# A change to a kernel

A Trainium2 kernel in raw Bass. Each change is traced through the code before it is run; then its result is given, and at the end why.

## The inputs

From the reference program:

~~~python
kernel_name = 'mk_metaformer_d1_conv_nchw256_0f2dba'
_drawn_inputs = setup_inputs
def setup_inputs(seed: int = 0):
    np.random.seed(seed)
    _w = jnp.asarray
    def _rec_inputs():
        import jax
        import jax.numpy as jnp
        _gk = jax.random.key(seed)
        x = -0.0009896 + 1 * jax.random.normal(jax.random.fold_in(_gk, 1), (2, 256, 56, 56), jnp.float32)
        return x
    x = _rec_inputs()
    def _L0_conv_setup():
        import jax, jax.numpy as jnp
        import numpy as np
        K = 7
        NH = 8
        def _window_start(L, k):
            i = jnp.arange(L)
            return jnp.clip(i - k // 2, 0, L - k)
        key = jax.random.key(seed)
        ks = jax.random.split(key, 5)
        B, C, H, W = (2, 256, 56, 56)
        return {'x': jax.random.normal(ks[0], (B, C, H, W), dtype=jnp.float32), 'w_qkv': jax.random.normal(ks[1], (3 * C, C), dtype=jnp.float32) * 0.02, 'b_qkv': jnp.zeros((3 * C,), dtype=jnp.float32), 'rpb': jax.random.normal(ks[2], (NH, 2 * K - 1, 2 * K - 1), dtype=jnp.float32) * 0.02, 'w_proj': jax.random.normal(ks[3], (C, C), dtype=jnp.float32) * 0.02, 'b_proj': jnp.zeros((C,), dtype=jnp.float32)}
    _L0_conv_all = _L0_conv_setup()
    _L0_conv_in = {k: v for k, v in _L0_conv_all.items() if k in ('w_qkv', 'b_qkv', 'rpb', 'w_proj', 'b_proj', )}
    del _L0_conv_all
    def _L0_ffn_setup():
        import jax, jax.numpy as jnp
        import numpy as np
        TOP_K = 2
        key = jax.random.key(seed)
        ks = jax.random.split(key, 4)
        B, L, D, H, E = (8, 4096, 256, 1024, 8)
        s = 0.02
        return {'x': jax.random.normal(ks[0], (B, L, D), jnp.float32), 'Wg': jax.random.normal(ks[1], (D, E), jnp.float32) * s, 'bg': jnp.zeros((E,), jnp.float32), 'W1': jax.random.normal(ks[2], (E, D, H), jnp.float32) * s, 'b1': jnp.zeros((E, H), jnp.float32), 'W2': jax.random.normal(ks[3], (E, H, D), jnp.float32) * s, 'b2': jnp.zeros((E, D), jnp.float32)}
    _L0_ffn_all = _L0_ffn_setup()
    _L0_ffn_in = {k: v for k, v in _L0_ffn_all.items() if k in ('Wg', 'bg', 'W1', 'b1', 'W2', 'b2', )}
    del _L0_ffn_all
    return {
        "x": x,
        "L0_conv_w_qkv": _L0_conv_in["w_qkv"],
        "L0_conv_b_qkv": _L0_conv_in["b_qkv"],
        "L0_conv_rpb": _L0_conv_in["rpb"],
        "L0_conv_w_proj": _L0_conv_in["w_proj"],
        "L0_conv_b_proj": _L0_conv_in["b_proj"],
        "L0_ffn_Wg": _L0_ffn_in["Wg"],
        "L0_ffn_bg": _L0_ffn_in["bg"],
        "L0_ffn_W1": _L0_ffn_in["W1"],
        "L0_ffn_b1": _L0_ffn_in["b1"],
        "L0_ffn_W2": _L0_ffn_in["W2"],
        "L0_ffn_b2": _L0_ffn_in["b2"],
    }
def setup_inputs(seed=0):
    import zlib
    import numpy as np
    out = dict(_drawn_inputs(seed))
    spreads = {'L0_conv_b_qkv': (0.0, 0.1),
     'L0_conv_b_proj': (0.0, 0.1),
     'L0_ffn_bg': (0.0, 0.1),
     'L0_ffn_b1': (0.0, 0.307),
     'L0_ffn_b2': (0.0, 0.1)}
    factors = {'L0_conv_w_qkv': 3.096, 'L0_conv_rpb': 28.237}
    for name, (base, spread) in spreads.items():
        noise = np.random.default_rng([zlib.crc32(name.encode()), seed]).standard_normal(out[name].shape)
        drawn = base * np.exp(spread * noise) if base else spread * noise
        out[name] = jnp.asarray(drawn.astype(out[name].dtype))
    for name, factor in factors.items():
        out[name] = (out[name] * factor).astype(out[name].dtype)
    return out
~~~

## The kernel

This version passes the check below. Parts that the changes do not touch are left out, as marked.

~~~python
import concourse.bass as bass
from concourse import mybir
from contextlib import ExitStack
F32 = mybir.dt.float32
F16 = mybir.dt.float16
BF16 = mybir.dt.bfloat16
I32 = mybir.dt.int32
U32 = mybir.dt.uint32
ALU = mybir.AluOpType
ACT = mybir.ActivationFunctionType
AX = mybir.AxisListType
B, C, H, W = 2, 256, 56, 56
TOKENS = B * H * W
KC = C // 128
NH, HD, WIN = 8, 32, 7
HALF = WIN // 2
QR, QC = 8, 14
QT = QR * QC
KR, KCOL = QR + WIN - 1, QC + WIN - 1
KEYS = KR * KCOL
BANDS = H // QR
# ... lines 22 to 25 left out
TILES = TOKENS // QT
KCHUNK = [(0, 5), (5, 5), (10, 4)]
CK = 5 * KCOL
# ... lines 29 to 34 left out
HC = FH // 128
# ... lines 36 to 41 left out
WSCALE = 64.0
# ... lines 43 to 50 left out
    act.activation(hi, w_in, ACT.Copy, scale=WSCALE)
    return act.activation(w_in, w_in, ACT.Copy, scale=WSCALE)
def stage_a(nc, x, wqkv, bqk, bv, rpb, w1, ident, rpb_pad, rpb_cols, qk_hi, qk_lo, v_rows, bias, w1s):
    with ExitStack() as c:
        def sb(name, shape, dt):
            return c.enter_context(nc.sbuf_tensor(name, shape, dt))
        def sem(name):
            return c.enter_context(nc.semaphore(name))
# ... lines 59 to 76 left out
        v_sb = sb("a_v", [QT, 2, TPG, NH, 2, HD], F16)
        w1_in = sb("a_w1_in", [128, 2, WCH], F32)
        pad = sb("a_pad", [NH, PAD_R, PAD_C], F32)
        ps_t = c.enter_context(nc.psum_tensor("a_ps_t", [128, KC, 512], F32))
        ps_q = c.enter_context(nc.psum_tensor("a_ps_q", [128, 4, 512], F32))
        ps_v = c.enter_context(nc.psum_tensor("a_ps_v", [128, 2, 512], F32))
        consts = sem("a_consts")
        ident_in = sem("a_ident_in")
# ... lines 85 to 93 left out
        t_ok = sem("a_t_ok")
        hi_ok = sem("a_hi_ok")
# ... lines 96 to 119 left out
        with nc.Block() as block:
            @block.sync
            def _(sp):
# ... lines 123 to 128 left out
                def step(s, tok, e, left):
# ... lines 130 to 134 left out
                    if e is not None:
                        load_w1(s, e)
                    sp.wait_ge(qk_out, s + 1)
                    sp.dma_start(qk_hi[:, :, bass.ds(tok, BAND)], o_hi[:, s]).then_inc(stored_hi[s], 16)
                    sp.dma_start(qk_lo[:, :, bass.ds(tok, BAND)], o_lo[:, s]).then_inc(stored_lo[s], 16)
                    sp.wait_ge(v_out, s + 1)
                    sp.dma_start(v_rows[bass.ds(tok, BAND), :].rearrange("(t p) c -> p t c", p=QT),
                                 v_sb[:, s].rearrange("p t h a d -> p t (h a d)")).then_inc(stored_v[s], 16)
                load(0, 0)
                sp.dma_start(id_a[:, :], ident).then_inc(ident_in, 16)
# ... lines 145 to 157 left out
                with sp.Fori(0, GROUPS // 2 - 2) as i:
# ... lines 159 to 168 left out
            @block.vector
            def _(dve):
# ... lines 171 to 184 left out
                def scale(s):
# ... lines 186 to 190 left out
                    for t in range(TPG):
                        last = dve.tensor_scalar(xn[:, s, t, :], xg[:, s, t, :], st2[:, s, t, 0:1], rs[:, s, t:t + 1],
                                                 ALU.subtract, ALU.mult)
                    last.then_inc(xn_ok, 1)
                def low_half(s):
                    dve.wait_ge(hi_ok, 1)
                    dve.sem_inc(hi_ok, -1)
                    dve.tensor_tensor(xt_lo[:, s], ps_t[:, :, 0:BAND], xt_hi[:, s], ALU.subtract).then_inc(xt_ok, 1)
                def step(s, last):
# ... lines 200 to 203 left out
                    for m in range(4):
                        dve.wait_ge(qh_ok, m + 1)
                        b = b_qk[:, m:m + 1]
                        if m < 2:
                            for t in range(COLS):
                                low = dve.scalar_tensor_tensor(
# ... lines 210 to 212 left out
                                    ALU.add, ALU.subtract)
                        else:
                            low = dve.scalar_tensor_tensor(o_lo[:, s, m, :], ps_q[:, m, 0:BAND], b, o_hi[:, s, m, :],
                                                           ALU.add, ALU.subtract)
# ... lines 217 to 222 left out
                    if not last:
                        low_half(1 - s)
# ... lines 225 to 243 left out
                dve.tensor_tensor(w_lo[:, :, :], w_f[:, :, :], w_hi[:, :, :], ALU.subtract).then_inc(w_ok, 1)
                low_half(0)
                with dve.Fori(0, GROUPS // 2 - 1):
# ... lines 247 to 252 left out
            @block.scalar
            def _(act):
# ... lines 255 to 257 left out
                def roots(s):
                    act.wait_ge(var_ok, 1)
                    act.sem_inc(var_ok, -1)
                    act.activation(sd[:, s, :], st2[:, s, :, 1], ACT.Sqrt, bias=eps[:, :]).then_inc(sd_ok, 1)
                def high_half(s):
                    act.wait_ge(t_ok, 1)
                    act.sem_inc(t_ok, -1)
                    act.copy(xt_hi[:, s], ps_t[:, :, 0:BAND]).then_inc(hi_ok, 1)
# ... lines 266 to 269 left out
                def step(s, e, last):
# ... lines 271 to 274 left out
                    for m in range(4):
                        act.wait_ge(q_ok, m + 1)
                        act.activation(by_tile(o_hi, s, m), by_row(ps_q[:, m, 0:BAND]), ACT.Identity,
                                       bias=b_qk[:, m:m + 1]).then_inc(qh_ok, 1)
# ... lines 279 to 286 left out
                    act.copy(v_sb[:, s, :, :, 0, :], v_f[:, s].rearrange("p t (h d) -> p t h d", h=NH)
# ... lines 288 to 293 left out
                with act.Fori(0, GROUPS // 2 - 1) as i:
# ... lines 295 to 301 left out
            @block.gpsimd
            def _(pool):
                def split_w1(s, e, first):
                    pool.wait_ge(w1_hi, 1)
                    pool.sem_inc(w1_hi, -1)
                    for a, b in ((0, 128), (128, WCH)):
                        low = pool.tensor_tensor(w1_part(1, e, s)[:, a:b], w1_in[:, s, a:b], w1_part(0, e, s)[:, a:b],
                                                 ALU.subtract)
                        if a == 0 and not first:
# ... lines 311 to 323 left out
                for i in range(QR):
                    pool.dma_start(bias[i * QC:(i + 1) * QC], rpb_cols[:, :, QR - 1 - i:QR - 1 - i + BIAS_R, :]
                                   ).then_inc(pad_in, 16)
                with pool.Fori(0, GROUPS // 2) as i:
                    for s in range(2):
                        pool.wait_ge(vh_ok, 1)
                        pool.sem_inc(vh_ok, -1)
                        pool.tensor_tensor(v_sb[:, s, :, :, 1, :], v_f[:, s].rearrange("p t (h d) -> p t h d", h=NH),
                                           v_sb[:, s, :, :, 0, :], ALU.subtract).then_inc(v_out, 1)
                        split_w1(s, i + 1, False)
                pool.wait_ge(pad_in, 32 + 16 * QC + 16 * QR)
            @block.tensor
            def _(pe):
                pe.wait_ge(ident_in, 16)
                parts = ((w_hi, xt_hi), (w_hi, xt_lo), (w_lo, xt_hi))
                def transposes(s):
# ... lines 340 to 345 left out
                    last.then_inc(t_ok, 1)
# ... lines 347 to 363 left out
                                           xx[:, s, k, t * QT:(t + 1) * QT], w[:, k, 2 * C:3 * C],
                                           start=n == 0, stop=n == 3 * KC - 1)
                        if t % 2:
                            mm.then_inc(v_ok, 1)
                transposes(0)
                pe.wait_ge(w_ok, 1)
                with pe.Fori(0, GROUPS // 2 - 1):
                    for s in range(2):
# ... lines 372 to 396 stand in the diff
        band_in = [sem(f"b_band_in{i}") for i in range(2)]
        v_in = [sem(f"b_v_in{i}") for i in range(4)]
        clear = sem("b_clear")
        s_ok = sem("b_s_ok")
        m_ok = sem("b_m_ok")
# ... lines 402 to 411 stand in the diff
        qk_used = sem("b_qk_used")
        stored = [sem(f"b_stored{i}") for i in range(2)]
        grid = attn.rearrange("(b h w) c -> b h w c", b=B, h=H)
# ... lines 415 to 429 stand in the diff
                def load_band(s, r, r0):
                    cls = 0 if isinstance(r, int) and r == 0 else (2 if isinstance(r, int) and r == BANDS - 1 else 1)
                    q0 = s * H * W + r * BAND
                    k0 = s * H * W + r0 * W
                    for part, src in enumerate((qk_hi, qk_hi, qk_lo)):
                        for m in range(2):
                            sp.dma_start(q_st[32 * part:32 * part + 32, s, 4 * m:4 * m + 4, :],
                                         src[:, m, bass.ds(q0, BAND)].rearrange("(h d) n -> d h n", d=HD)
                                         ).then_inc(band_in[s], 16)
                    for part, src in enumerate((qk_hi, qk_lo, qk_hi)):
# ... lines 440 to 443 left out
                    sp.dma_start(k_st[96:128, s], k_mask[cls].rearrange("p (a n) -> p a n", a=1
                                                                      ).to_broadcast([32, NH, KR * W])
                                 ).then_inc(band_in[s], 16)
                def load_v(s, t, r0):
                    for j, (a, n) in enumerate(KCHUNK):
                        sp.dma_start(v_st[0:n * KCOL, t, j, :],
                                     v_grid[s, bass.ds(r0 + a, n), key_col(t):key_col(t) + KCOL, :]
                                     ).then_inc(v_in[t], 16)
                def pair(r, r0, r_next, r0_next):
                    for s in range(2):
                        for t in range(COLS):
# ... lines 455 to 460 left out
                            elif r_next is not None:
                                load_v(0, t, r0_next)
                            if r_next is not None and t == COLS - 2:
                                sp.wait_ge(qk_used, s + 1)
                                load_band(s, r_next, r0_next)
                    if r_next is not None:
# ... lines 467 to 473 left out
                with sp.Fori(1, BANDS - 2) as r:
                    pair(r, r * QR - HALF, r + 1, (r + 1) * QR - HALF)
                pair(BANDS - 2, (BANDS - 2) * QR - HALF, BANDS - 1, H - KR)
                pair(BANDS - 1, H - KR, None, None)
            @block.tensor
            def _(pe):
                pe.wait_ge(ident_in, 16)
                pe.wait_ge(clear, 1)
                pe.wait_ge(q_mask_in, 32)
                def scores(j):
                    s, t, h = j // (COLS * NH), j // NH % COLS, j % NH
                    if j % (COLS * NH) == 0:
                        pe.wait_ge(band_in[s], 13 * 16)
                        pe.sem_inc(band_in[s], -13 * 16)
                    q = q_st[:, s, h, t * QT:(t + 1) * QT]
                    k = k_st[:, s, h, :].rearrange("p (r w) -> p r w", w=W)[:, :, key_col(t):key_col(t) + KCOL]
                    mm = pe.matmul(ps_s[0:QT, j % 4, 0:KEYS], q, k, start=True, stop=True).then_inc(s_ok, 1)
                    if j % (COLS * NH) == COLS * NH - 1:
# ... lines 492 to 503 stand in the diff
                    if h == 0:
                        pe.wait_ge(v_in[t], 48)
                        pe.sem_inc(v_in[t], -48)
                    terms = [(m, half, part) for m in range(3) for half, part in ((0, 0), (0, 1), (1, 0))]
                    for i, (m, half, part) in enumerate(terms):
                        keys, at = KCHUNK[m][1] * KCOL, (2 * h + part) * HD
                        last = pe.matmul(ps_o[:, n % 2, h * HD:(h + 1) * HD], pt_sb[0:keys, j % 4, 3 * half + m, :],
                                         v_st[0:keys, t, m, at:at + HD], start=i == 0, stop=i == len(terms) - 1)
                        if i == 0 and signal is not None:
                            last.then_inc(signal, 1)
# ... lines 514 to 532 stand in the diff
                            values(va, qk_used if band_done is not None else None)
                    for q, n in used.items():
                        pe.sem_inc(q, -n)
                pair(True, False)
                with pe.Fori(1, BANDS - 1):
                    pair(False, False)
                pair(False, True)
# ... lines 540 to 546 stand in the diff
                    n, h, t = j // NH, j % NH, j // NH % COLS
# ... lines 548 to 569 stand in the diff
                        dve.sem_inc(stored[n % 2], -16)
                        take(norm)
                        dve.tensor_tensor(o_sb[:, n % 2, :].rearrange("p (h d) -> p h d", h=NH),
                                          ps_o[0:QT, n % 2, 0:C].rearrange("p (h d) -> p h d", h=NH),
# ... lines 574 to 587 stand in the diff
                        done = earlier(k, NH + V_LAG, first)
                        if done is not None and done % NH == 0 and done < NHT:
                            normalise(done // NH)
                    used[s_ok] = NHT
                    for q, n in used.items():
                        dve.sem_inc(q, -n)
                pair(row_offset(0), True, False)
                with dve.Fori(1, BANDS - 1):
                    pair(row_offset(1), False, False)
                pair(row_offset(BANDS - 1), False, True)
                for s in range(2):
                    dve.wait_ge(stored[s], 16)
            @block.scalar
            def _(act):
# ... lines 602 to 634 stand in the diff
            return c.enter_context(nc.sbuf_tensor(name, shape, dt))
        def sem(name):
            return c.enter_context(nc.semaphore(name))
        id_c = sb("c_ident", [128, 128], F32)
        w_p = sb("c_w_p", [128, KC, C], F32)
        w_g = sb("c_w_g", [128, KC, E], F32)
        b_p = sb("c_b_p", [QT, C], F32)
        b_g = sb("c_b_g", [QT, E], F32)
# ... lines 643 to 647 left out
        xs = sb("c_xs", [QT, 2, TPG, 2, C], F16)
# ... lines 649 to 654 left out
        ps_a = c.enter_context(nc.psum_tensor("c_ps_a", [128, KC, 512], F32))
        ps_p = c.enter_context(nc.psum_tensor("c_ps_p", [128, 2, 512], F32))
        ps_x = c.enter_context(nc.psum_tensor("c_ps_x", [128, KC, 512], F32))
        ps_g = c.enter_context(nc.psum_tensor("c_ps_g", [128, 2, 512], F32))
# ... lines 659 to 667 left out
        p_ok = sem("c_p_ok")
# ... lines 669 to 674 left out
        hi_ok = sem("c_hi_ok")
# ... lines 676 to 681 left out
        with nc.Block() as block:
            @block.sync
            def _(sp):
                def load(s, tok):
                    sp.dma_start(a_sb[:, s], rows(attn, tok)).then_inc(a_in[s], 16)
                    sp.dma_start(x_sb[:, s], rows(x, tok)).then_inc(x_in[s], 16)
                def step(s, tok, last):
                    sp.wait_ge(out_ok, s + 1)
                    sp.dma_start(rows(x1_dram, tok), x1[:, s]).then_inc(st_x1[s], 16)
                    sp.dma_start(rows(xs_dram, tok), xs[:, s].rearrange("p t a c -> p t (a c)")).then_inc(st_xs[s], 16)
                    if not last:
                        load(s, tok + 2 * BAND)
                load(0, 0)
                for dst, src in ((w_p[:, :, :], wproj), (w_g[:, :, :], wg), (id_c[:, :], ident)):
                    sp.dma_start(dst, src).then_inc(w_in, 16)
                sp.dma_start(b_p[:, :], bproj.to_broadcast([QT, C])).then_inc(bp_in, 16)
                sp.dma_start(b_g[:, :], bg.to_broadcast([QT, E])).then_inc(bg_in, 16)
                load(1, BAND)
                with sp.Fori(0, GROUPS // 2 - 1) as i:
                    for s in range(2):
                        step(s, (2 * i + s) * BAND, False)
                    sp.sem_inc(out_ok, -2)
                for s in range(2):
                    step(s, (GROUPS - 2 + s) * BAND, True)
            @block.tensor
            def _(pe):
# ... lines 708 to 718 left out
                def project():
                    pe.wait_ge(a_ev, 1)
                    pe.sem_inc(a_ev, -1)
                    for t in range(TPG):
                        for k in range(KC):
                            last = pe.matmul(ps_p[0:QT, t // 2, (t % 2) * C:(t % 2 + 1) * C],
                                             at[:, k, t * QT:(t + 1) * QT], w_p[:, k, :], start=k == 0, stop=k == KC - 1)
                    last.then_inc(p_ok, 1)
# ... lines 727 to 747 left out
                with pe.Fori(0, GROUPS // 2 - 1):
# ... lines 749 to 752 left out
            @block.scalar
            def _(act):
                for s in range(2):
                    act.sem_inc(st_xs[s], 16)
                act.wait_ge(eps_ok, 1)
                def take(dst, src, ready, done):
                    act.wait_ge(ready, 1)
                    act.sem_inc(ready, -1)
                    act.copy(dst, src).then_inc(done, 1)
                def roots(s):
                    act.wait_ge(var_ok, 1)
                    act.sem_inc(var_ok, -1)
                    act.activation(sd[:, s, :], st2[:, s, :, 1], ACT.Sqrt, bias=eps[:, :]).then_inc(sd_ok, 1)
                def high_half(s):
                    act.wait_ge(st_xs[s], 16)
                    act.sem_inc(st_xs[s], -16)
                    act.copy(xs[:, s, :, 0, :], xn[:, s]).then_inc(hi_ok, 1)
                def step(s, last):
                    if not last:
                        take(at[:, :, :], ps_a[:, :, 0:BAND], a_tr, a_ev)
                    take(xt[:, :, :], ps_x[:, :, 0:BAND], x_tr, x_ev)
                    high_half(s)
                    if not last:
                        roots(1 - s)
                take(at[:, :, :], ps_a[:, :, 0:BAND], a_tr, a_ev)
                roots(0)
                with act.Fori(0, GROUPS // 2 - 1):
                    for s in range(2):
                        step(s, False)
                step(0, False)
                step(1, True)
                for s in range(2):
                    act.wait_ge(st_xs[s], 16)
            @block.gpsimd
            def _(pool):
                pool.wait_ge(bp_in, 16)
                def add_bias(s):
                    pool.wait_ge(x_in[s], 16)
                    pool.sem_inc(x_in[s], -16)
                    pool.tensor_tensor(x_sb[:, s], x_sb[:, s], b_p[:, :].rearrange("p (a c) -> p a c", a=1
                                                                                 ).to_broadcast([QT, TPG, C]), ALU.add
                                       ).then_inc(xb_ok, 1)
                def low_half(s):
                    pool.wait_ge(hi_ok, 1)
                    pool.sem_inc(hi_ok, -1)
                    pool.tensor_tensor(xs[:, s, :, 1, :], xn[:, s], xs[:, s, :, 0, :], ALU.subtract).then_inc(out_ok, 1)
                add_bias(0)
                with pool.Fori(0, GROUPS // 2 - 1):
                    for s in range(2):
                        add_bias(1 - s)
                        low_half(s)
                add_bias(1)
                low_half(0)
                low_half(1)
            @block.vector
            def _(dve):
# ... lines 809 to 812 left out
                def residual_and_norm(s):
# ... lines 814 to 817 left out
                    dve.wait_ge(p_ok, 1)
                    dve.sem_inc(p_ok, -1)
                    dve.tensor_tensor(x1[:, s].rearrange("p (b t) c -> p b (t c)", b=2), ps_p[0:QT, :, :],
# ... lines 821 to 834 left out
                    for t in range(TPG):
                        last = dve.tensor_scalar(xn[:, s, t, :], x1[:, s, t, :], st2[:, s, t, 0:1], rs[:, s, t:t + 1],
                                                 ALU.subtract, ALU.mult)
# ... lines 838 to 845 left out
                with dve.Fori(0, GROUPS // 2 - 1) as i:
# ... lines 847 to 854 left out
def stage_d(nc, logits, consts_f, tri, iota_hi, iota_lo, w2, gates, tok_idx, dst_idx, tile_expert, w2s):
    with ExitStack() as c:
        def sb(name, shape, dt):
            return c.enter_context(nc.sbuf_tensor(name, shape, dt))
        def sem(name):
            return c.enter_context(nc.semaphore(name))
# ... lines 861 to 882 left out
        slot_i = sb("d_slot_i", [QT, BLOCKS], I32)
        part_i = sb("d_part_i", [QT, 2, BLOCKS], I32)
# ... lines 885 to 890 left out
        ps = c.enter_context(nc.psum_tensor("d_ps", [128, 4, 512], F32))
        ps_i = c.enter_context(nc.psum_tensor("d_ps_i", [128, 512], F32))
# ... lines 893 to 915 left out
        with nc.Block() as block:
            @block.sync
            def _(sp):
                sp.dma_start(cf[:, :], consts_f).then_inc(c_in, 16)
                sp.dma_start(i_hi[:, :], iota_hi).then_inc(c_in, 16)
                sp.dma_start(i_lo[:, :], iota_lo).then_inc(c_in, 16)
                sp.dma_start(tri_sb[:, :, :], tri).then_inc(tri_in, 16)
                def load_w2(s, e):
                    sp.dma_start(w_in[:, s], w2[:, bass.ds(e, 1), s * WCH:(s + 1) * WCH
                                                ].rearrange("p a n -> p (a n)")).then_inc(w_ld[s], 16)
                for s in range(2):
                    load_w2(s, 0)
                with sp.Fori(0, E - 1) as e:
                    for s in range(2):
                        sp.wait_ge(w_free, s + 1)
                        load_w2(s, e + 1)
                    sp.sem_inc(w_free, -2)
            @block.vector
            def _(dve):
# ... lines 935 to 955 left out
                dve.tensor_tensor(diff[:, :], top[:, 1, :], top[:, 0, :], ALU.subtract).then_inc(diff_ok, 1)
# ... lines 957 to 976 left out
                for k in range(2):
                    half = upto[:, k * TILES:(k + 1) * TILES, :]
# ... lines 979 to 1013 left out
            def _(act):
                act.wait_ge(diff_ok, 1)
                act.activation(ex[:, :], diff[:, :], ACT.Exp).then_inc(ex_ok, 1)
                with act.Fori(0, E) as e:
                    for s in range(2):
                        act.wait_ge(w_ld[s], 16)
                        act.sem_inc(w_ld[s], -16)
                        split_on_act(act, w_in[:, s], w2_part(0, e, s)).then_inc(w_hi, 1)
            @block.gpsimd
            def _(pool):
                with pool.Fori(0, E) as e:
                    for s in range(2):
                        pool.wait_ge(w_hi, 1)
                        pool.sem_inc(w_hi, -1)
                        pool.tensor_tensor(w2_part(1, e, s), w_in[:, s], w2_part(0, e, s), ALU.subtract
                                           ).then_inc(w_free, 1)
            @block.tensor
            def _(pe):
                pe.wait_ge(tri_in, 16)
                pe.wait_ge(hot_ok, 1)
                for n in range(2):
                    for k in range(2):
                        last = pe.matmul(ps[0:QT, 2 * n + k, 0:TILES * E], tri_sb[:, n, :],
                                         hot_b[:, k * TILES:(k + 1) * TILES, :].rearrange("p t e -> p (t e)"),
                                         start=True, stop=True)
                last.then_inc(cnt_ok, 1)
                def block_product(j, first, final):
                    pe.wait_ge(pair_ok, j + 1)
                    pe.matmul(ps_i[:, 0:HALVES], b_hot[:, j, :], a_hot[:, j, :], start=first, stop=final
                              ).then_inc(pair_used, 1)
                for j in range(4):
                    block_product(j, j == 0, False)
                pe.sem_inc(pair_ok, -4)
                with pe.Fori(1, BLOCKS // 4 - 1):
                    for j in range(4):
                        block_product(j, False, False)
                    pe.sem_inc(pair_ok, -4)
                for j in range(4):
                    block_product(j, False, j == 3)
# ... lines 1053 to 1062 left out
def stage_e(nc, xs_dram, y_dram, w1s, w2s, b1, b2, ident16, tok_idx, dst_idx, tile_expert):
    with ExitStack() as c:
        def sb(name, shape, dt):
            return c.enter_context(nc.sbuf_tensor(name, shape, dt))
        def sem(name):
            return c.enter_context(nc.semaphore(name))
        U = 4
        id_e = sb("e_ident", [128, 128], F16)
        b1_sb = sb("e_b1", [128, E * HC], F32)
        b2_sb = sb("e_b2", [128, E, C], F32)
        xg = sb("e_xg", [128, U, 2, 2 * C], F16)
        xt = sb("e_xt", [128, 2, 2, 4, 128], F16)
        gf = sb("e_gf", [128, 4, ST], F32)
        g_hi = sb("e_g_hi", [128, 2, HC, ST], F16)
        g_lo = sb("e_g_lo", [128, 2, HC, ST], F16)
        y_sb = sb("e_y", [128, 2, 2, C], F32)
        gi = sb("e_gi", [128, U, 2], I32)
        si = sb("e_si", [128, 2, 2], I32)
        ps_x = c.enter_context(nc.psum_tensor("e_ps_x", [128, 2 * 4 * 128], F16))
        ps_h = c.enter_context(nc.psum_tensor("e_ps_h", [128, 4, 512], F32))
        ps_y = c.enter_context(nc.psum_tensor("e_ps_y", [128, 2, 512], F32))
# ... lines 1084 to 1092 left out
        hi_ok = sem("e_hi_ok")
# ... lines 1094 to 1097 left out
        with nc.Block() as block:
            @block.sync
            def _(sp):
                sp.dma_start(id_e[:, :], ident16).then_inc(id_in, 16)
                sp.dma_start(b1_sb[:, :], b1).then_inc(b1_in, 16)
                sp.dma_start(b2_sb[:, :, :].rearrange("p e c -> p (e c)"), b2.to_broadcast([128, E * C])
                             ).then_inc(b2_in, 16)
            @block.gpsimd
            def _(pool):
# ... lines 1107 to 1128 left out
                with pool.Fori(0, NT // U - 1) as i:
# ... lines 1130 to 1134 left out
            @block.tensor
            def _(pe):
# ... lines 1137 to 1144 left out
                def up(m, e, first):
# ... lines 1146 to 1148 left out
                    for hc in range(HC):
                        if not first or hc >= 4:
                            pe.wait_ge(gs_ok, hc - 3 + (0 if first else HC))
# ... lines 1152 to 1160 left out
                    if not first:
# ... lines 1162 to 1179 left out
                with pe.Fori(0, NT // U - 1) as i:
# ... lines 1181 to 1193 left out
            @block.scalar
            def _(act):
                act.wait_ge(b1_in, 16)
                with act.Fori(0, NT // 2) as i:
                    for j in range(2):
                        e = act.value_load(tile_expert[0:1, bass.ds(2 * i + j, 1)], min_val=0, max_val=E - 1)
                        for hc in range(HC):
                            act.wait_ge(h_ok, j * HC + hc + 1)
                            act.activation(gf[:, hc % 4, :], ps_h[:, hc % 4, 0:ST], ACT.Gelu,
                                           bias=b1_sb[:, bass.ds(e * HC + hc, 1)], scale=1.0 / WSCALE).then_inc(g_ok, 1)
                    act.sem_inc(h_ok, -2 * HC)
            @block.vector
            def _(dve):
                dve.wait_ge(b2_in, 16)
                def take_x(s):
                    dve.wait_ge(x_tr, 1)
                    dve.sem_inc(x_tr, -1)
                    dve.tensor_copy(xt[:, s].rearrange("p h q n -> p (h q n)").bitcast(I32), ps_x[:, :].bitcast(I32)
                                    ).then_inc(xt_ok, 1)
                def split(s):
                    for hc in range(HC):
                        dve.wait_ge(g_ok, hc + 1)
                        dve.tensor_copy(g_hi[:, s, hc, :], gf[:, hc % 4, :]).then_inc(hi_ok, 1)
                        dve.wait_ge(hi_ok, hc + 1)
                        dve.tensor_tensor(g_lo[:, s, hc, :], gf[:, hc % 4, :], g_hi[:, s, hc, :], ALU.subtract
                                          ).then_inc(gs_ok, 1)
                    dve.sem_inc(g_ok, -HC)
                    dve.sem_inc(hi_ok, -HC)
                def take_y(s, n, scatters):
                    e = dve.value_load(tile_expert[0:1, bass.ds(n, 1)], min_val=0, max_val=E - 1)
                    if scatters is not None:
# ... lines 1225 to 1237 left out
                with dve.Fori(1, NT // 2 - 1) as i:
# ... lines 1239 to 1247 left out
def stage_f(nc, x1_dram, y_dram, gates, out):
    with ExitStack() as c:
        def sb(name, shape, dt):
            return c.enter_context(nc.sbuf_tensor(name, shape, dt))
        def sem(name):
            return c.enter_context(nc.semaphore(name))
# ... lines 1254 to 1261 left out
        used = sem("f_used")
        def rows(t, tok):
            return t[bass.ds(tok, BAND), :].rearrange("(t p) c -> p t c", p=QT)
        with nc.Block() as block:
            @block.sync
            def _(sp):
                def load(s, tok):
                    sp.dma_start(x1[:, s], rows(x1_dram, tok)).then_inc(in_ok[s], 16)
                    for k in range(2):
                        sp.dma_start(y[:, s, k], rows(y_dram, tok + k * TOKENS)).then_inc(in_ok[s], 16)
                for s in range(U):
                    load(s, s * BAND)
                with sp.Fori(0, GROUPS // U - 1) as i:
                    for s in range(U):
                        sp.wait_ge(used, s + 1)
                        sp.dma_start(rows(out, (U * i + s) * BAND), o[:, s]).then_inc(stored[s], 16)
                        load(s, (U * i + s + U) * BAND)
                    sp.sem_inc(used, -U)
                for s in range(U):
                    sp.wait_ge(used, s + 1)
                    sp.dma_start(rows(out, (GROUPS - U + s) * BAND), o[:, s]).then_inc(stored[s], 16)
            @block.vector
            def _(dve):
                for s in range(U):
                    dve.sem_inc(stored[s], 16)
                with dve.Fori(0, GROUPS // U) as i:
                    for s in range(U):
                        dve.wait_ge(in_ok[s], 48)
                        dve.sem_inc(in_ok[s], -48)
                        dve.wait_ge(stored[s], 16)
                        dve.sem_inc(stored[s], -16)
                        for k, (dst, src, done) in enumerate(((t1, x1, half_ok), (o, t1, used))):
                            for t in range(TPG):
                                last = dve.scalar_tensor_tensor(dst[:, s, t, :], y[:, s, k, t, :],
                                                                gates[:, k, bass.ds((U * i + s) * TPG + t, 1)],
                                                                src[:, s, t, :], ALU.mult, ALU.add)
                            last.then_inc(done, 1)
                            if k == 0:
                                dve.wait_ge(half_ok, 1)
                                dve.sem_inc(half_ok, -1)
                for s in range(U):
                    dve.wait_ge(stored[s], 16)
# ... lines 1304 to 1306 left out
def masks():
# ... lines 1308 to 1314 left out
    for cls, r in enumerate((0, 1, BANDS - 1)):
# ... lines 1316 to 1323 left out
def program(nc, t, out):
    def scratch(name, shape, dt):
        return nc.dram_tensor(name, shape, dt, kind="Internal").ap()
    qk_hi = scratch("qk_hi", [128, 4, TOKENS], F16)
    qk_lo = scratch("qk_lo", [128, 4, TOKENS], F16)
    v_rows = scratch("v_rows", [TOKENS, 2 * C], F16)
    rpb_pad = scratch("rpb_pad", [NH, PAD_R, PAD_C], F32)
    rpb_cols = scratch("rpb_cols", [QC, NH, PAD_R, BIAS_C], F32)
    attn = scratch("attn", [TOKENS, C], F32)
    x1 = scratch("x1", [TOKENS, C], F32)
    xs = scratch("xs", [TOKENS, 2 * C], F16)
    y = scratch("y", [CHOICES + SLOTS, C], F32)
    with ExitStack() as c:
        w1s = c.enter_context(nc.sbuf_tensor("w1s", [128, E, 2, EW], F16))
# ... lines 1338 to 1344 stand in the diff
        tok_idx = c.enter_context(nc.sbuf_tensor("tok_idx", [128, HALVES], I32))
        dst_idx = c.enter_context(nc.sbuf_tensor("dst_idx", [128, HALVES], I32))
        tile_expert = c.enter_context(nc.sbuf_tensor("tile_expert", [1, NT], I32))
        stage_c(nc, t["x"], attn, t["wproj"], t["bproj"], t["wg"], t["bg"], t["ident"], x1, xs, logits)
        stage_d(nc, logits, t["consts"], t["tri"], t["iota_hi"], t["iota_lo"], t["w2"], gates, tok_idx, dst_idx,
                tile_expert, w2s)
        stage_e(nc, xs, y, w1s, w2s, t["b1"], t["b2"], t["ident16"], tok_idx, dst_idx, tile_expert)
        stage_f(nc, x1, y, gates, out)
def kernel(**inputs):
# ... lines 1354 to 1357 left out
    q_mask, k_mask = masks()
    consts, tri = routing_constants()
    arrays = {
# ... lines 1361 to 1373 left out
        "ident": np.eye(128, dtype=np.float32),
        "ident16": np.eye(128, dtype=np.float16),
        "q_mask": q_mask,
        "k_mask": k_mask,
# ... lines 1378 to 1390 left out
~~~

## The check

Each version is built for the chip and then run in the instruction-level simulator with its race detector on. The run must end, and the outputs must be finite and agree with the reference within bounds. A version can fail by a data race, a semaphore race, a deadlock, NaN or inf, wrong values, a read of memory that it has not written, or a refusal by the build. The simulator fills memory that was never written with NaN and refuses most reads of bytes that still belong to an earlier tile. The race detector takes semaphore waits and drains, with what follows from them, as order. Queue order serves between TensorE's matmuls and transposes, except in the row-tile case below; on another engine it does not order a compute instruction's write after an earlier compute instruction's read, whatever the distance. It also counts as data races, when nothing orders them, two engines on one PSUM bank and 32-partition quadrant, reads included; two matmuls from different row tiles of one tiling mode into one bank and quadrant; and two Pool instructions in which different Q7 cores both read or both write the same 16 partitions, the cores being counted from each operand's start partition. A wait on an engine's compute instruction covers its earlier compute instructions. Most reads of SBUF or PSUM bytes last written under another tensor's name are refused, padding included.

## Change 1, to the kernel above

~~~diff
--- before.py
+++ after.py
@@ -372,25 +372,24 @@
                         step(s, False)
                 step(0, False)
                 step(1, True)
-def stage_b(nc, qk_hi, qk_lo, v_rows, bias, q_mask, k_mask, ident16, attn):
+def stage_b(nc, qk_hi, qk_lo, v_rows, bias, q_mask, k_mask, ident, attn):
     with ExitStack() as c:
         def sb(name, shape, dt):
             return c.enter_context(nc.sbuf_tensor(name, shape, dt))
         def sem(name):
             return c.enter_context(nc.semaphore(name))
-        id_b = sb("b_ident", [128, 128], F16)
+        id_b = sb("b_ident", [128, 128], F32)
         q_st = sb("b_q", [128, 2, NH, BAND], F16)
         k_st = sb("b_k", [128, 2, NH, KR * W], F16)
         v_st = sb("b_v", [CK, 4, 3, NH * 2 * HD], F16)
-        s_sb = sb("b_s", [QT, 8, KEYS], F32)
-        p16 = sb("b_p16", [QT, 8, 2 * KEYS + 48], F16)
+        s_sb = sb("b_s", [QT, 8, KEYS + 48], F32)
         pt_sb = sb("b_pt", [CK, 4, 6, 128], F16)
         neg_max = sb("b_neg_max", [QT, 4, NH], F32)
         total = sb("b_total", [QT, 4, NH], F32)
         inv = sb("b_inv", [QT, 2, NH], F32)
         o_sb = sb("b_o", [QT, 2, C], F32)
         ps_s = c.enter_context(nc.psum_tensor("b_ps_s", [128, 4, 512], F32))
-        ps_p = c.enter_context(nc.psum_tensor("b_ps_p", [128, 2, 1024], F16))
+        ps_p = c.enter_context(nc.psum_tensor("b_ps_p", [128, 2, 512], F32))
         ps_o = c.enter_context(nc.psum_tensor("b_ps_o", [128, 2, 512], F32))
         ident_in = sem("b_ident_in")
         q_mask_in = sem("b_q_mask_in")
@@ -402,10 +401,7 @@
         p_ok = sem("b_p_ok")
         hi_ok = sem("b_hi_ok")
         lo_ok = sem("b_lo_ok")
-        t_ok_act = sem("b_t_ok_act")
-        t_ok_dve = sem("b_t_ok_dve")
-        pt_ok_act = sem("b_pt_ok_act")
-        pt_ok_dve = sem("b_pt_ok_dve")
+        t_ok = sem("b_t_ok")
         o_ok = sem("b_o_ok")
         norm = sem("b_norm")
         o_out = sem("b_o_out")
@@ -415,15 +411,13 @@
         v_grid = v_rows.rearrange("(b h w) c -> b h w c", b=B, h=H)
         TP = 2 * COLS
         NHT = TP * NH
-        CAST_LAG, READ_LAG, T_LAG, EVAC_LAG, V_LAG = 2, 6, 8, 8, 10
-        def on_dve(j):
-            return j % 4 == 3
+        T_LAG, HI_LAG, LO_LAG, V_LAG = 4, 4, 5, 6
         def earlier(k, lag, first):
             return k - lag if k >= lag else (None if first else k - lag + NHT)
         with nc.Block() as block:
             @block.sync
             def _(sp):
-                sp.dma_start(id_b[:, :], ident16).then_inc(ident_in, 16)
+                sp.dma_start(id_b[:, :], ident).then_inc(ident_in, 16)
                 for s in range(2):
                     sp.dma_start(q_st[96:128, s], q_mask.rearrange("p (a n) -> p a n", a=1).to_broadcast([32, NH, BAND])
                                  ).then_inc(q_mask_in, 16)
@@ -492,12 +486,10 @@
                         return s
                     return None
                 def transposes(j):
-                    for half in range(2):
-                        for n, (a, _) in enumerate(KCHUNK):
-                            m = 3 * half + n
-                            last = pe.transpose(ps_p[:, j % 2, m * QT:(m + 1) * QT],
-                                                p16[:, j % 8, half * KEYS + a * KCOL:][:, 0:128], id_b[0:QT, 0:QT])
-                    last.then_inc(t_ok_dve if on_dve(j) else t_ok_act, 1)
+                    for n, (a, _) in enumerate(KCHUNK):
+                        last = pe.transpose(ps_p[:, j % 2, n * QT:(n + 1) * QT], s_sb[:, j % 8, a * KCOL:a * KCOL + 128],
+                                            id_b[0:QT, 0:QT])
+                    last.then_inc(t_ok, 1)
                 def values(j, signal=None):
                     n, h = j // NH, j % NH
                     t = n % COLS
@@ -514,19 +506,17 @@
                     if h == NH - 1:
                         last.then_inc(o_ok, 1)
                 def pair(first, last):
-                    used = {q: 0 for q in (lo_ok, pt_ok_act, pt_ok_dve)}
+                    used = {q: 0 for q in (p_ok, lo_ok)}
                     def take(q):
                         used[q] += 1
                         pe.wait_ge(q, used[q])
                     for k in range(NHT + (V_LAG if last else 0)):
-                        lo, tr, va = (earlier(k, lag, first) for lag in (READ_LAG, T_LAG, V_LAG))
-                        if first and k == 4:
-                            pe.wait_ge(lo_ok, 1)
-                        if lo is not None and lo < NHT:
-                            take(lo_ok)
+                        tr, va = (earlier(k, lag, first) for lag in (T_LAG, V_LAG))
+                        if tr is not None and tr < NHT:
+                            take(p_ok)
                         band_done = scores(k) if k < NHT else None
                         if va is not None:
-                            take(pt_ok_dve if on_dve(va) else pt_ok_act)
+                            take(lo_ok)
                         if tr is not None and tr < NHT:
                             transposes(tr)
                         if va is not None:
@@ -540,7 +530,7 @@
             @block.vector
             def _(dve):
                 dve.memset(pt_sb[:, :, :, :].rearrange("p a m q -> p (a m q)").bitcast(F32), 0.0)
-                dve.memset(p16[:, :, :].rearrange("p a n -> p (a n)").bitcast(F32), 0.0).then_inc(clear, 1)
+                dve.memset(s_sb[:, :, KEYS:KEYS + 48], 0.0).then_inc(clear, 1)
                 for s in range(2):
                     dve.sem_inc(stored[s], 16)
                 def bias_and_max(j, off):
@@ -548,22 +538,19 @@
                     y, xx = off + WIN - 1, key_col(t) - t * QC + WIN - 1
                     dve.wait_ge(s_ok, j + 1)
                     dve.tensor_tensor_reduce(
-                        out=s_sb[:, j % 8, :].rearrange("p (r w) -> p r w", w=KCOL),
+                        out=s_sb[:, j % 8, 0:KEYS].rearrange("p (r w) -> p r w", w=KCOL),
                         in0=ps_s[0:QT, j % 4, 0:KEYS].rearrange("p (r w) -> p r w", w=KCOL),
                         in1=bias[:, h, y:y + KR, xx:xx + KCOL], scale=-1.0, scalar=3.0e38, op0=ALU.add, op1=ALU.min,
                         accum_out=neg_max[:, n % 4, h:h + 1]).then_inc(m_ok, 1)
                 def pair(off, first, last):
-                    used = {q: 0 for q in (p_ok, t_ok_dve, o_ok, norm)}
+                    used = {q: 0 for q in (hi_ok, o_ok, norm)}
                     def take(q):
                         used[q] += 1
                         dve.wait_ge(q, used[q])
-                    def evacuate(j):
-                        take(t_ok_dve)
-                        dve.tensor_copy(pt_sb[:, j % 4, :, :].bitcast(I32)[:, :, 0:QT // 2],
-                                        ps_p[0:CK, j % 2, 0:6 * QT].bitcast(I32).rearrange("p (m q) -> p m q", m=6)).then_inc(pt_ok_dve, 1)
-                    def cast(j):
-                        take(p_ok)
-                        dve.tensor_copy(p16[:, j % 8, 0:KEYS], s_sb[:, j % 8, :]).then_inc(hi_ok, 1)
+                    def low_half(j):
+                        take(hi_ok)
+                        dve.tensor_tensor(pt_sb[:, j % 4, 3:6, 0:QT], ps_p[0:CK, j % 2, 0:3 * QT].rearrange("p (m q) -> p m q", m=3),
+                                          pt_sb[:, j % 4, 0:3, 0:QT], ALU.subtract).then_inc(lo_ok, 1)
                     def normalise(n):
                         take(o_ok)
                         dve.wait_ge(stored[n % 2], 16)
@@ -574,14 +561,12 @@
                                           inv[:, n % 2, :].rearrange("p (h a) -> p h a", a=1).to_broadcast([QT, NH, HD]),
                                           ALU.mult).then_inc(o_out, 1)
                     for k in range(NHT + (NH + 3 if last else 0)):
-                        ev, ca = earlier(k, EVAC_LAG, first), earlier(k, CAST_LAG, first)
+                        lo = earlier(k, LO_LAG, first)
                         if k < NHT:
                             bias_and_max(k, off)
-                        if ev is not None and ev < NHT and on_dve(ev):
-                            evacuate(ev)
-                        if ca is not None and ca < NHT:
-                            cast(ca)
-                        summed = earlier(k, 2 * NH, first)
+                        if lo is not None and lo < NHT:
+                            low_half(lo)
+                        summed = earlier(k, NH + LO_LAG - 1, first)
                         if summed is not None and summed % NH == 0 and summed < NHT:
                             n = summed // NH
                             dve.reciprocal(inv[:, n % 2, :], total[:, n % 4, :]).then_inc(norm, 1)
@@ -602,33 +587,25 @@
                 def exponential(j):
                     n, h = j // NH, j % NH
                     act.wait_ge(m_ok, j + 1)
-                    act.activation(s_sb[:, j % 8, :], s_sb[:, j % 8, :], ACT.Exp, bias=neg_max[:, n % 4, h:h + 1],
+                    act.activation(s_sb[:, j % 8, 0:KEYS], s_sb[:, j % 8, 0:KEYS], ACT.Exp, bias=neg_max[:, n % 4, h:h + 1],
                                    scale=-1.0, accum_out=total[:, n % 4, h:h + 1]).then_inc(p_ok, 1)
                 def pair(first, last):
                     used = 0
-                    for k in range(NHT + (EVAC_LAG if last else 0)):
-                        ev = earlier(k, EVAC_LAG, first)
-                        if ev is not None and not on_dve(ev):
-                            used += 1
-                            act.wait_ge(t_ok_act, used)
-                            act.copy(pt_sb[:, ev % 4, :, :].bitcast(I32)[:, :, 0:QT // 2],
-                                     ps_p[0:CK, ev % 2, 0:6 * QT].bitcast(I32).rearrange("p (m q) -> p m q", m=6)).then_inc(pt_ok_act, 1)
+                    for k in range(NHT + (HI_LAG if last else 0)):
                         if k < NHT:
                             exponential(k)
+                        hi = earlier(k, HI_LAG, first)
+                        if hi is not None and hi < NHT:
+                            used += 1
+                            act.wait_ge(t_ok, used)
+                            act.copy(pt_sb[:, hi % 4, 0:3, 0:QT],
+                                     ps_p[0:CK, hi % 2, 0:3 * QT].rearrange("p (m q) -> p m q", m=3)).then_inc(hi_ok, 1)
                     act.sem_inc(m_ok, -NHT)
-                    act.sem_inc(t_ok_act, -used)
+                    act.sem_inc(t_ok, -used)
                 pair(True, False)
                 with act.Fori(1, BANDS - 1):
                     pair(False, False)
                 pair(False, True)
-            @block.gpsimd
-            def _(pool):
-                with pool.Fori(0, BANDS):
-                    for j in range(NHT):
-                        pool.wait_ge(hi_ok, j + 1)
-                        pool.tensor_tensor(p16[:, j % 8, KEYS:2 * KEYS], s_sb[:, j % 8, :], p16[:, j % 8, 0:KEYS], ALU.subtract
-                                           ).then_inc(lo_ok, 1)
-                    pool.sem_inc(hi_ok, -NHT)
 def stage_c(nc, x, attn, wproj, bproj, wg, bg, ident, x1_dram, xs_dram, logits):
     with ExitStack() as c:
         def sb(name, shape, dt):
@@ -1338,7 +1315,7 @@
         with nc.sbuf_tensor("bias", [QT, NH, BIAS_R, BIAS_C], F32) as bias:
             stage_a(nc, t["x"], t["wqkv"], t["bqk"], t["bv"], t["rpb"], t["w1"], t["ident"], rpb_pad, rpb_cols,
                     qk_hi, qk_lo, v_rows, bias, w1s)
-            stage_b(nc, qk_hi, qk_lo, v_rows, bias, t["q_mask"], t["k_mask"], t["ident16"], attn)
+            stage_b(nc, qk_hi, qk_lo, v_rows, bias, t["q_mask"], t["k_mask"], t["ident"], attn)
         w2s = c.enter_context(nc.sbuf_tensor("w2s", [128, E, 2, EW], F16))
         logits = c.enter_context(nc.sbuf_tensor("logits", [QT, TILES, E], F32))
         gates = c.enter_context(nc.sbuf_tensor("gates", [QT, 2, TILES], F32))
~~~

### Trace

1. The hunks, in order.
- Signature and buffers: `id_b` becomes F32; `p16` goes; `s_sb` grows to [112, 8, 328] F32; `ps_p` becomes [128, 2, 512] F32.
- Semaphores: four go, `t_ok` comes.
- Lags: T_LAG 4, HI_LAG 4, LO_LAG 5, V_LAG 6; `id_b` loads `ident`.
- `transposes`: three fp32 transposes from `s_sb` into `ps_p[:, j % 2]`, then `t_ok`.
- TensorE `pair`: takes `p_ok` and `lo_ok`; the `k == 4` wait goes.
- VectorE: memset of the `s_sb` padding; `low_half` replaces `evacuate` and `cast`; the reciprocal lag goes from 16 to 12.
- ScalarE: `exponential(k)`, then a copy of `ps_p` into `pt_sb[:, hi % 4, 0:3]`, then `hi_ok`.
- The GpSimd block goes, with its waits on `hi_ok`.
- The call passes `t["ident"]`.

2. Numbers. QT = 112, KEYS = 280, CK = 100, BANDS = 7. The definition of COLS is left out; four `v_in` semaphores and 56/14 give 4, so NHT = 64. Write S, B, E, T, H, L, V for scores, bias_and_max, exponential, transposes, ScalarE copy, low_half, values. Program order at step k:
- TensorE: wait E(k-4), S(k), wait L(k-6), T(k-4), V(k-6).
- VectorE: B(k), L(k-5), reciprocal, normalise.
- ScalarE: E(k), H(k-4).

3. Space and legality. `ps_s` takes 4 banks, `ps_p` 2, `ps_o` 2: 8 as before. `s_sb` grows by 1536 bytes per partition, `id_b` by 256, and `p16` frees 9728. The transposes write columns up to 336 of 512, fp32 in and fp32 out; the Trainium skill's page "PSUM — Partial Sum Buffer" says a transpose writes its input dtype uncast. `low_half` has one PSUM input, which that page allows VectorE. Both new PSUM readers write F16 into SBUF.

4. Unwritten bytes? The chunks read columns 0:128, 100:228 and 200:328 of `s_sb`. B writes 0:280, the memset 280:328, and `pe.wait_ge(clear, 1)` orders the memset before TensorE. T writes all 128 partitions of columns 0:336; H and L read partitions 0:100 of them. Columns 112:128 of `pt_sb` keep the zero of the first memset, covered by the same `clear` wait, since it is the earlier VectorE instruction. H follows T, which follows `clear`, so the memset is also ordered before ScalarE's writes.

5. Semaphore counts per `pair`.
- TensorE `p_ok`: first 60 takes (k = 4..63), middle 64, last 68 (k = 0..67). The total is 60 + 5·64 + 68 = 448 = 7·64.
- TensorE `lo_ok`: 58, 64, 70, total 448.
- ScalarE `t_ok`: 60, 64, 68 over `range(NHT + 4)`.
- VectorE `hi_ok`: 59, 64, and in the last pair `range(75)` gives lo = 59..63, then 0..63, 69 takes. Total 448.
Each semaphore has one incrementing engine and one taker, which subtracts only what it has waited for.

6. Deadlock? S(k) needs E(k-4), from ScalarE step k-4. T(k-4) needs L(k-6), from VectorE step k-1, which needs B(k-1), so S(k-1), and H(k-6), from ScalarE step k-2, which needs T(k-6) of TensorE step k-2. ScalarE step k needs B(k) and T(k-4); T(k-4) needs nothing from ScalarE later than step k-2. Every edge points to an earlier step or an earlier position. In the tail, V(63) at TensorE k = 69 needs L(63) at VectorE k = 68; normalise(7) at k = 70 takes `o_ok` from V(63). No cycle forms.

7. `ps_s`, bank j % 4. S(k) overwrites what B(k-4) read. `take(p_ok)` reaches E(k-4), which ran after `act.wait_ge(m_ok, j + 1)`, so B(k-4) is complete. At first-pair k = 4 the take is value 1, E(0): this replaces the removed `k == 4` wait.

8. `ps_p`, bank j % 2. T(j) reuses the bank of T(j-2), read by H(j-2) and L(j-2). At TensorE step j+4, va = j-2 and `take(lo_ok)` precedes `transposes(tr)`; L(j-2) itself followed `take(hi_ok)` for H(j-2). First pair: T(0) and T(1) at k = 4, 5 have fresh banks; T(2) at k = 6 follows take 1, L(0). Do H(j) and L(j) read one bank together? L(j) waits for H(j). H(j+1) reads the other bank. H(j+2) waits on T(j+2), which follows L(j).

9. `s_sb`, slot j % 8. B(j) overwrites what T(j-8) read and E(j-8) wrote. VectorE ran L(j-8) at step j-3, after H(j-8), after `act.wait_ge(t_ok, used)` for T(j-8), after E(j-8). In the first pair B(8) follows L(0) at k = 5. T(j) reads after E(j) through `take(p_ok)`.

10. `pt_sb`, slot j % 4. H(j) overwrites what V(j-4) and L(j-4) read. V(j-4) is issued at TensorE step j+2, T(j) at step j+4, and a wait on T(j) covers TensorE's earlier instructions. V(j-4) came after the take of L(j-4). L(j) follows H(j), so its write of rows 3:6 is ordered too. V(j) reads after L(j), hence after H(j).

11. The reciprocal, now at k = 8n + 12. It reads `total[:, n % 4, :]`, last written by E(8n+7) through `accum_out`. Is E(8n+7) ordered before it? At that step `low_half(lo)` with lo = 8n+7 comes first and waits for H(8n+7), issued on ScalarE after E(8n+11), and T(8n+7) followed the `p_ok` increment of E(8n+7). For n = 7 it falls at k = 4 of the next pair, with lo = 63, and in the last pair also at k = 68. The overwrite of `total` by E(8n+32) follows B(8n+32), after `take(norm)` at k = 8n+14. `inv[:, n % 2]` was last read by normalise(n-2) at k = 8n-2: does anything order that read before the new write on the same engine? `normalise` waits `dve.wait_ge(stored[n % 2], 16)`, but for n that comes at 8n+14, after the reciprocal; normalise(n-1) waits for the other slot's store, of tile n-3. The next step follows this up.

12. Chains from normalise(n-2) back to VectorE before k = 8n+12. Its completion increments `o_out`, which the sync queue takes in lines 455 to 460, left out. After them stands `load_v(0, t, r0_next)`, and `values` waits `v_in[t]` at h = 0. `v_st` has four slots, so a load issued after the wait for tile n-2 serves a tile near n+2, whose V is at TensorE step 8n+22 or later, too late. The sync queue also issues `load_band` after `sp.wait_ge(qk_used, s + 1)`, only at `t == COLS - 2`. In the passing version the reciprocal stood at 8n+16 and normalise at 8n+18, so normalise(n-2) was at 8n+2: a gap of 14 steps, the same gap as now (8n-2 to 8n+12). One link serves both: normalise(n-1) at 8n+6 executes `take(norm)` on the reciprocal of n-1, issued at 8n+4, after normalise(n-2) at 8n-2. That wait covers the earlier VectorE instructions, so the write of `inv` is ordered.

13. `ps_o`, bank n % 2. V(8n) at TensorE step 8n+6 overwrites the bank that normalise(n-2) read at VectorE k = 8n-2. It follows the take of L(8n), at VectorE k = 8n+5, later than that normalise, so the wait covers it. normalise(n) at 8n+14 takes `o_ok` from V(8n+7). `neg_max` slot n % 4 is rewritten 32 items later, under step 9's chain.

14. Values. H gives the F16 high half of the transposed fp32 probabilities, L gives the remainder, at rows `3 * half + m` as `values` indexes them. The zero padding rows 80:100 of chunk 2 lie beyond keys = 80.

15. Weighing. Counts balance, no cycle appears, and each reuse has a chain of waits. The riskiest new access is the reciprocal's earlier read of `total`, closed by `take(hi_ok)` in `low_half` at the same step; the reuse of `ps_p` is closed by `take(lo_ok)` before `transposes(tr)`. The sync lines left out are the remaining unknown. The version is expected to pass.

Verdict before the run: it passes the check (chance of passing: 85 in 100).

### Result

The version passed the check. It also gave the right result on a Trainium2 chip.

## Why change 1 passed

A near version deadlocked:

~~~text
DeadlockException: Deadlock detected!
simulate(): machine quiescent with 65 timeline(s) still parked — deadlock:
  core 0 I-1562: parked on SemWait { wait: SyncWait { sync_type: semaphore, id: 149, ant_name: Some("b_lo_ok"), wait_mode: sem_ge_imm, wait_value: Some(11), wait_reg: None }, receive_overhead_ns: 29 }
  core 0 I-1577: parked o
~~~

From that version to this one:

~~~diff
--- before.py
+++ after.py
@@ -567,5 +567,5 @@
                         if lo is not None and lo < NHT:
                             low_half(lo)
-                        summed = earlier(k, 2 * NH, first)
+                        summed = earlier(k, NH + LO_LAG - 1, first)
                         if summed is not None and summed % NH == 0 and summed < NHT:
                             n = summed // NH
~~~

VectorE both increments and waits on `norm`: `dve.reciprocal(...).then_inc(norm, 1)` feeds `take(norm)` in `normalise`. The rule comes from the code: the reciprocal of tile n must be issued before `normalise(n)`, or VectorE waits on itself. `normalise(n)` stands at k = 8n + `NH + V_LAG`. The change cuts V_LAG from 10 to 6, moving it from 8n+18 to 8n+14. The earlier kernel's `2 * NH` (8n+16) was protected by that 18. The line that keeps this version right is `summed = earlier(k, NH + LO_LAG - 1, first)`, which is 8n+12. There `low_half` has just taken `hi_ok` for item 8n+7, which also orders the last write of `total` before the read.

The near version kept `2 * NH`. In the first `pair`, VectorE reaches `normalise(0)` at k = 14, two steps before the first reciprocal. By then `low_half` has run at most for items 0 to 9 (k = 5 to 14), so `lo_ok` cannot exceed 10. TensorE, its one taker, wants value 11 for va = 10 at k = 16. That matches I-1562 parked on `b_lo_ok` with `wait_value: Some(11)`. The printed message does not show VectorE's wait; the code makes it `take(norm)`, since `o_ok` comes from V(7) at TensorE k = 13 and `stored[0]` was raised by 16 at the start. Such a self-wait would hang a chip too (not run there).

The trace in hindsight. Steps 5 to 13 support the pass, with balanced counts (448 each) and a closing wait for each reuse they trace. The trace missed the tightest place: step 6 tested no edge on `norm`. Steps 11 and 12 give the positions 8n+12 and 8n+14 but use them for races on `total` and `inv`, noting that the reciprocal comes first without seeing that the other order would deadlock on `take(norm)`. Step 2 inferred COLS = 4 from a left-out definition. Step 12 guessed at the left-out sync lines, then closed on `take(norm)` without them. The pass settles step 15's doubt about those sync lines for this run.

To carry over. When a lag constant of a software pipeline changes, recompute the step of every item derived from it and of every item with a fixed lag. For each semaphore that one engine both increments and waits on, check that the increment is still issued first.
